# Expert feed-forward loop: weight splitting divided into up and down halves with their own semaphores, and hidden-unit work taken within its own expert on the scalar, vector and pool engines

A Trainium2 kernel in raw Bass, reviewed for correctness before it was run.

## The reference

~~~python
import numpy as np
import jax
import jax.numpy as jnp
def _softmax(x, axis=-1):
    return jax.nn.softmax(x, axis=axis)
def _gelu(x):
    return jax.nn.gelu(x, approximate=True)
def _silu(x):
    return jax.nn.silu(x)
def _sigmoid(x):
    return jax.nn.sigmoid(x)
def _layernorm(x, axis=-1, eps=1e-05):
    m = jnp.mean(x, axis=axis, keepdims=True)
    v = jnp.var(x, axis=axis, keepdims=True)
    return (x - m) / jnp.sqrt(v + eps)
def _scatter_add(tgt, idx, src, axis=0):
    return tgt.at[idx].add(src)
def _segment_sum(src, seg, n):
    return jax.ops.segment_sum(src, seg, n)
kernel_name = 'mk_seq_postln_d1_jaxref_r8_69b791'
def setup_inputs(seed: int=0):
    np.random.seed(seed)
    _w = jnp.asarray
    def _L0_attn_setup():
        import jax, jax.numpy as jnp
        import numpy as np
        B, T, C = (1, 256, 256)
        N_HEADS, N_KV_HEADS = (32, 8)
        D_HEAD = C // N_HEADS
        WINDOW = 64
        ROPE_BASE = 10000.0
        def _rope_tables(seq_len, d_head, dtype):
            inv_freq = 1.0 / ROPE_BASE ** (jnp.arange(0, d_head, 2, dtype=jnp.float32) / d_head)
            t = jnp.arange(seq_len, dtype=jnp.float32)
            freqs = t[:, None] * inv_freq[None, :]
            emb = jnp.concatenate([freqs, freqs], axis=-1)
            return (jnp.cos(emb).astype(dtype), jnp.sin(emb).astype(dtype))
        def _rotate_half(u):
            d = u.shape[-1]
            return jnp.concatenate([-u[..., d // 2:], u[..., :d // 2]], axis=-1)
        key = jax.random.key(seed)
        ks = jax.random.split(key, 5)
        s = 0.02
        return {'x': jax.random.normal(ks[0], (B, T, C), dtype=jnp.float32), 'wq': jax.random.normal(ks[1], (C, N_HEADS * D_HEAD), dtype=jnp.float32) * s, 'wk': jax.random.normal(ks[2], (C, N_KV_HEADS * D_HEAD), dtype=jnp.float32) * s, 'wv': jax.random.normal(ks[3], (C, N_KV_HEADS * D_HEAD), dtype=jnp.float32) * s, 'wo': jax.random.normal(ks[4], (N_HEADS * D_HEAD, C), dtype=jnp.float32) * s}
    _L0_attn_in = _L0_attn_setup()
    def _L0_ffn_setup():
        import jax, jax.numpy as jnp
        import numpy as np
        ALPHA = 1.702
        LIMIT = 7.0
        TOP_K = 4
        B, S, H = (1, 128, 256)
        E, D = (16, 256)
        key = jax.random.key(seed)
        ks = jax.random.split(key, 7)
        s = 0.02
        return {'hidden_states': jax.random.normal(ks[0], (B, S, H), dtype=jnp.float32), 'router_weight': jax.random.normal(ks[1], (E, H), dtype=jnp.float32) * s, 'router_bias': jax.random.normal(ks[2], (E,), dtype=jnp.float32) * s, 'gate_up_proj': jax.random.normal(ks[3], (E, H, 2 * D), dtype=jnp.float32) * s, 'gate_up_proj_bias': jax.random.normal(ks[4], (E, 2 * D), dtype=jnp.float32) * s, 'down_proj': jax.random.normal(ks[5], (E, D, H), dtype=jnp.float32) * s, 'down_proj_bias': jax.random.normal(ks[6], (E, H), dtype=jnp.float32) * s}
    _L0_ffn_in = _L0_ffn_setup()
    _d = {'L0_attn_x': _L0_attn_in['x'], 'L0_attn_wq': _L0_attn_in['wq'], 'L0_attn_wk': _L0_attn_in['wk'], 'L0_attn_wv': _L0_attn_in['wv'], 'L0_attn_wo': _L0_attn_in['wo'], 'L0_ffn_router_weight': _L0_ffn_in['router_weight'], 'L0_ffn_router_bias': _L0_ffn_in['router_bias'], 'L0_ffn_gate_up_proj': _L0_ffn_in['gate_up_proj'], 'L0_ffn_gate_up_proj_bias': _L0_ffn_in['gate_up_proj_bias'], 'L0_ffn_down_proj': _L0_ffn_in['down_proj'], 'L0_ffn_down_proj_bias': _L0_ffn_in['down_proj_bias']}
    _x0 = _d['L0_attn_x']
    _d['L0_attn_x'] = jax.random.normal(jax.random.fold_in(jax.random.key(seed), 1), (1, 1024, 256), dtype=_x0.dtype)
    del _x0
    return _d
def reference(L0_attn_x, L0_attn_wq, L0_attn_wk, L0_attn_wv, L0_attn_wo, L0_ffn_router_weight, L0_ffn_router_bias, L0_ffn_gate_up_proj, L0_ffn_gate_up_proj_bias, L0_ffn_down_proj, L0_ffn_down_proj_bias):
    def _L0_attn_ref(x, wq, wk, wv, wo):
        import jax, jax.numpy as jnp
        import numpy as np
        B, T, C = (1, 256, 256)
        N_HEADS, N_KV_HEADS = (32, 8)
        D_HEAD = C // N_HEADS
        WINDOW = 64
        ROPE_BASE = 10000.0
        def _rope_tables(seq_len, d_head, dtype):
            inv_freq = 1.0 / ROPE_BASE ** (jnp.arange(0, d_head, 2, dtype=jnp.float32) / d_head)
            t = jnp.arange(seq_len, dtype=jnp.float32)
            freqs = t[:, None] * inv_freq[None, :]
            emb = jnp.concatenate([freqs, freqs], axis=-1)
            return (jnp.cos(emb).astype(dtype), jnp.sin(emb).astype(dtype))
        def _rotate_half(u):
            d = u.shape[-1]
            return jnp.concatenate([-u[..., d // 2:], u[..., :d // 2]], axis=-1)
        b, t, c = x.shape
        n_rep = N_HEADS // N_KV_HEADS
        q = (x @ wq).reshape(b, t, N_HEADS, D_HEAD)
        k = (x @ wk).reshape(b, t, N_KV_HEADS, D_HEAD)
        v = (x @ wv).reshape(b, t, N_KV_HEADS, D_HEAD)
        cos, sin = _rope_tables(t, D_HEAD, x.dtype)
        cos = cos[None, :, None, :]
        sin = sin[None, :, None, :]
        q = q * cos + _rotate_half(q) * sin
        k = k * cos + _rotate_half(k) * sin
        k = jnp.repeat(k, n_rep, axis=2)
        v = jnp.repeat(v, n_rep, axis=2)
        scale = 1.0 / np.sqrt(D_HEAD)
        scores = jnp.einsum('bqhd,bkhd->bhqk', q, k) * scale
        qi = jnp.arange(t)[:, None]
        ki = jnp.arange(t)[None, :]
        allowed = (ki <= qi) & (qi - ki <= WINDOW)
        scores = jnp.where(allowed[None, None, :, :], scores, -jnp.inf)
        attn = jax.nn.softmax(scores, axis=-1)
        out = jnp.einsum('bhqk,bkhd->bqhd', attn, v).reshape(b, t, N_HEADS * D_HEAD)
        return out @ wo
    def _L0_ffn_ref(hidden_states, router_weight, router_bias, gate_up_proj, gate_up_proj_bias, down_proj, down_proj_bias):
        import jax, jax.numpy as jnp
        import numpy as np
        ALPHA = 1.702
        LIMIT = 7.0
        TOP_K = 4
        B, S, H = (1, 128, 256)
        E, D = (16, 256)
        batch, seq, hdim = hidden_states.shape
        x = hidden_states.reshape(-1, hdim)
        T = x.shape[0]
        logits = x @ router_weight.T + router_bias
        top_val, top_idx = jax.lax.top_k(logits, TOP_K)
        top_val = jax.nn.softmax(top_val, axis=-1)
        router_scores = jnp.zeros_like(logits).at[jnp.arange(T)[:, None], top_idx].set(top_val)
        gate_up = jnp.einsum('th,ehd->etd', x, gate_up_proj) + gate_up_proj_bias[:, None, :]
        gate = gate_up[..., ::2]
        up = gate_up[..., 1::2]
        gate = jnp.minimum(gate, LIMIT)
        up = jnp.clip(up, -LIMIT, LIMIT)
        glu = gate * jax.nn.sigmoid(gate * ALPHA)
        out = jnp.einsum('etd,edh->eth', (up + 1.0) * glu, down_proj) + down_proj_bias[:, None, :]
        out = out * router_scores.T[:, :, None]
        out = out.sum(axis=0)
        return out.reshape(batch, seq, hdim)
    x = L0_attn_x
    x = _layernorm(x + _L0_attn_ref(x, L0_attn_wq, L0_attn_wk, L0_attn_wv, L0_attn_wo), axis=-1)
    x = _layernorm(x + _L0_ffn_ref(x, L0_ffn_router_weight, L0_ffn_router_bias, L0_ffn_gate_up_proj, L0_ffn_gate_up_proj_bias, L0_ffn_down_proj, L0_ffn_down_proj_bias), axis=-1)
    return x
_drawn_inputs = setup_inputs
def setup_inputs(seed=0):
    import zlib
    import numpy as np
    out = dict(_drawn_inputs(seed))
    spreads = {}
    factors = {'L0_attn_wq': 8.0,
     'L0_attn_wk': 8.0,
     'L0_attn_wv': 3.794,
     'L0_attn_wo': 4.004,
     'L0_ffn_router_bias': 8.0,
     'L0_ffn_gate_up_proj_bias': 26.827,
     'L0_ffn_down_proj_bias': 5.555}
    for name, (base, spread) in spreads.items():
        noise = np.random.default_rng([zlib.crc32(name.encode()), seed]).standard_normal(out[name].shape)
        drawn = base * np.exp(spread * noise) if base else spread * noise
        out[name] = jnp.asarray(drawn.astype(out[name].dtype))
    for name, factor in factors.items():
        out[name] = (out[name] * factor).astype(out[name].dtype)
    return out
~~~

## The kernel before

This version passed the check below.

Parts that the change does not touch are left out, as marked.

~~~python
from contextlib import ExitStack
import numpy as np
import concourse.bass as bass
from concourse import mybir
ALU = mybir.AluOpType
ACT = mybir.ActivationFunctionType
AX = mybir.AxisListType
F32 = mybir.dt.float32
F32R = mybir.dt.float32r
BF16 = mybir.dt.bfloat16
I32 = mybir.dt.int32
U32 = mybir.dt.uint32
T, C = 1024, 256
HEADS, KV, DH = 32, 8, 8
WINDOW = 64
REP = HEADS // KV
P = 128
TILES = T // P
Q = 64
CC = C // P
FEAT = 32
GRP = 4
HALVES = KV // GRP
ROW_NEGMAX = 3 * DH
ROW_PAD = 3 * DH + 2
NEG = -1e30
E, D, TOPK = 16, 256, 4
ALPHA, LIMIT = 1.702, 7.0
EPS = 1e-5
ROOT_STEPS = 4
QKV = C + 2 * KV * DH
QK_HEADS = HEADS + KV
# ... lines 33 to 35 left out
def constants():
# ... lines 37 to 44 left out
    mask_q = np.tile(np.concatenate([mask, mask], 0), (1, GRP))
    mask_k = np.tile(mask.T, (1, 8))
# ... lines 47 to 55 left out
    small = np.concatenate([group, key_pad, lo_row, np.tile(np.arange(E, dtype=np.float32), (P, 1))], 1)
# ... lines 57 to 61 left out
def build(nc, a, out):
    with ExitStack() as ctx:
        def sb(name, shape, dt=F32):
            return ctx.enter_context(nc.sbuf_tensor(name, shape, dt))
        def sem(name):
            return ctx.enter_context(nc.semaphore(name))
# ... lines 68 to 95 left out
        up_b = sb("up_b", [P, E, 4])
        w_up = [sb(f"w_up{i}", [P, CC, 2 * D]) for i in range(2)]
        w_up_hi = [sb(f"w_up_hi{i}", [P, CC, 2 * D], F32R) for i in range(2)]
        w_up_lo = [sb(f"w_up_lo{i}", [P, CC, 2 * D], F32R) for i in range(2)]
        w_dn = [sb(f"w_dn{i}", [P, CC, C]) for i in range(2)]
        w_dn_hi = [sb(f"w_dn_hi{i}", [P, CC, C], F32R) for i in range(2)]
        w_dn_lo = [sb(f"w_dn_lo{i}", [P, CC, C], F32R) for i in range(2)]
        shared = ctx.enter_context(ExitStack())
        def sb(name, shape, dt=F32):
            return shared.enter_context(nc.sbuf_tensor(name, shape, dt))
# ... lines 106 to 135 left out
        bank = [ctx.enter_context(nc.psum_tensor(f"bank{i}", [P, 512], F32)) for i in range(8)]
# ... lines 137 to 148 left out
        def sb(name, shape, dt=F32):
            return ctx.enter_context(nc.sbuf_tensor(name, shape, dt))
        scores_e = sb("scores_e", [P, TILES, E])
        top_val = sb("top_val", [P, TILES, 8])
        top_idx = sb("top_idx", [P, TILES, 8], U32)
        top_idx_f = sb("top_idx_f", [P, TILES, 8])
        top_rel = sb("top_rel", [P, TILES, TOPK])
        top_exp = sb("top_exp", [P, TILES, TOPK])
        top_sum = sb("top_sum", [P, TILES])
        top_inv = sb("top_inv", [P, TILES])
        top_w = sb("top_w", [P, TILES, TOPK])
        top_hot = sb("top_hot", [P, TILES, TOPK, E])
        top_hot_w = sb("top_hot_w", [P, TILES, TOPK, E])
        scores_t = sb("scores_t", [E, T])
        gate = [sb(f"gate{i}", [P, 512]) for i in range(2)]
        up = [sb(f"up{i}", [P, 512]) for i in range(2)]
        up1 = [sb(f"up1_{i}", [P, 512]) for i in range(2)]
        glu = [sb(f"glu{i}", [P, 512]) for i in range(2)]
        hid = [sb(f"hid{i}", [P, 512]) for i in range(2)]
        hid_hi = [sb(f"hid_hi{i}", [P, CC, 512], F32R) for i in range(2)]
        hid_lo = [sb(f"hid_lo{i}", [P, CC, 512], F32R) for i in range(2)]
        acc = sb("acc", [P, TILES, C])
        out_stats = sb("out_stats", [P, TILES, 6])
        out_mv = sb("out_mv", [P, TILES, 2])
        out_var = sb("out_var", [P, TILES])
        out_rstd = sb("out_rstd", [P, TILES])
        for n in ("bias_in", "w_in0", "w_in1", "w_hi_ready", "w_ready", "gu_free", "gu_done", "gate_ready", "up_ready",
                  "up1_ready", "glu_ready", "hid_ready", "hid_hi_ready", "hid_lo_ready", "hid_free", "y_done", "y_free",
                  "top_done", "top_rel_ready", "top_exp_ready", "top_sum_ready", "top_inv_ready", "top_w_ready",
                  "top_idx_f_ready", "hot_ready", "hot_w_ready", "scores_ready", "scores_transposed", "scores_t_ready",
                  "bias_done", "acc_ready", "out_stats_ready", "out_mv_ready", "out_var_ready", "out_rstd_ready", "out_ready", "stored"):
            s[n] = sem(n)
        def experts(eng, expert):
            expert(0, 0, 0, first=True)
            with eng.Fori(0, E // 2 - 1) as i:
                expert(2 * i + 1, i, 1)
                expert(2 * i + 2, i + 1, 0)
            expert(E - 1, E // 2 - 1, 1, last=True)
        def ffn_sync(sp):
            sp.dma_start(down_b[:, :], a["down_b"]).then_inc(s["bias_in"], 16)
            sp.dma_start(up_b[:, :, :], a["up_b"]).then_inc(s["bias_in"], 16)
            def load(e, k):
                sp.dma_start(w_up[k][:, :, :], a["w_up"].rearrange("e (c p) n -> p e c n", p=P)[:, bass.ds(e, 1), :, :]
                             .rearrange("p o c n -> p (o c) n")).then_inc(s[f"w_in{k}"], 16)
                sp.dma_start(w_dn[k][:, :, :], a["w_dn"].rearrange("e (c p) n -> p e c n", p=P)[:, bass.ds(e, 1), :, :]
                             .rearrange("p o c n -> p (o c) n")).then_inc(s[f"w_in{k}"], 16)
            load(0, 0)
            load(1, 1)
            with sp.Fori(1, E // 2) as i:
                for k in range(2):
                    sp.wait_ge(s["w_ready"], 2 * i + k - 1)
                    load(2 * i + k, k)
            out_t = out.rearrange("b (t p) c -> p (b t) c", p=P)
            for c in range(2):
                sp.wait_ge(s["out_ready"], 4 * c + 4)
                sp.dma_start(out_t[:, 4 * c:4 * c + 4, :], z_res[:, 4 * c:4 * c + 4, :]).then_inc(s["stored"], 16)
            sp.wait_ge(s["stored"], 32)
        def ffn_tensor(pe):
            def unit(e, k, c, h):
                n = 4 * e + 2 * c + h
                if c == 0 and h == 0:
                    pe.wait_ge(s["w_ready"], e + 1)
                pe.wait_ge(s["gu_free"], n + 1)
                for m in range(2):
                    w0 = m * D + h * P
                    i = 0
                    for kc in range(CC):
                        for w, z in ((w_up_hi, zT_hi), (w_up_lo, zT_hi), (w_up_hi, zT_lo)):
                            mm = pe.matmul(bank[2 * h + m][:, :], w[k][:, kc, w0:w0 + P], z[:, kc, c * 512:(c + 1) * 512],
                                           start=i == 0, stop=i == 3 * CC - 1)
                            i += 1
                mm.then_inc(s["gu_done"], 1)
            def down(e, k, c):
                pe.wait_ge(s["hid_lo_ready"], 4 * e + 2 * c + 2)
                for pair in range(2):
                    pe.wait_ge(s["y_free"], 4 * e + 2 * c + pair + 1)
                    for tile in range(2):
                        t0 = (2 * pair + tile) * P
                        i = 0
                        for h in range(CC):
                            for x, w in ((hid_hi, w_dn_hi), (hid_lo, w_dn_hi), (hid_hi, w_dn_lo)):
                                mm = pe.matmul(bank[4 + 2 * c + pair][:, tile * C:(tile + 1) * C], x[c][:, h, t0:t0 + P],
                                               w[k][:, h, :], start=i == 0, stop=i == 3 * CC - 1)
                                i += 1
                    mm.then_inc(s["y_done"], 1)
            def score_bias():
                pe.wait_ge(s["scores_ready"], 1)
                pe.wait_ge(s["bias_in"], 32)
                for t in range(TILES):
                    m = pe.transpose(bank[4 + t // 4][0:E, t % 4 * P:(t % 4 + 1) * P], scores_e[:, t, :], ident[:, :])
                m.then_inc(s["scores_transposed"], 1)
                pe.wait_ge(s["scores_t_ready"], 1)
                for b in (6, 7, 4, 5):
                    for tile in range(2):
                        t = 2 * ((b - 6) % 4) + tile
                        m = pe.matmul(bank[b][:, tile * C:(tile + 1) * C], scores_t[:, t * P:(t + 1) * P], down_b[:, :],
                                      start=True, stop=True)
                    m.then_inc(s["bias_done"], 1)
            def expert(e, i, k, first=False, last=False):
                unit(e, k, 0, 0)
                unit(e, k, 0, 1)
                if first:
                    score_bias()
                else:
                    down(e - 1, 1 - k, 1)
                unit(e, k, 1, 0)
                unit(e, k, 1, 1)
                down(e, k, 0)
            pe.wait_ge(s["zT_lo_ready"], TILES)
            experts(pe, expert)
            down(E - 1, 1, 1)
        def ffn_scalar(act):
            def gelu(e, c, h, first):
                n = 4 * e + 2 * c + h
                act.wait_ge(s["gate_ready"], n + 1)
                if not (first and c == 0):
                    act.wait_ge(s["hid_ready"], n - 1)
                act.activation(glu[h][:, :], gate[h][:, :], ACT.Gelu_apprx_sigmoid).then_inc(s["glu_ready"], 1)
            def hi_of_hidden(e, c, h):
                n = 4 * e + 2 * c + h
                act.wait_ge(s["hid_ready"], n + 1)
                if not (isinstance(e, int) and e == 0):
                    act.wait_ge(s["y_done"], 4 * (e - 1) + 2 * c + 2)
                act.activation(hid_hi[c][:, h, :], hid[h][:, :], ACT.Copy).then_inc(s["hid_hi_ready"], 1)
            def split(e, i, k, early=False):
                act.wait_ge(s[f"w_in{k}"], 32 * i + 32)
                if not early:
                    act.wait_ge(s["y_done"], 4 * (e - 1))
                act.activation(w_up_hi[k][:, :, :], w_up[k][:, :, :], ACT.Copy)
                act.activation(w_dn_hi[k][:, :, :], w_dn[k][:, :, :], ACT.Copy).then_inc(s["w_hi_ready"], 1)
            def expert(e, i, k, first=False, last=False):
                gelu(e, 0, 0, first)
                if not first:
                    hi_of_hidden(e - 1, 1, 1)
                gelu(e, 0, 1, first)
                hi_of_hidden(e, 0, 0)
                gelu(e, 1, 0, first)
                hi_of_hidden(e, 0, 1)
                gelu(e, 1, 1, first)
                hi_of_hidden(e, 1, 0)
                if not last:
                    split(e + 1, i + k, 1 - k, first)
            split(0, 0, 0, True)
            act.wait_ge(s["top_rel_ready"], 1)
            act.activation(top_exp[:, :, :], top_rel[:, :, :], ACT.Exp).then_inc(s["top_exp_ready"], 1)
            act.wait_ge(s["scores_transposed"], 1)
            for h in range(2):
                m = act.activation(scores_t[:, h * 512:(h + 1) * 512], bank[4 + h][0:E, :], ACT.Copy)
            m.then_inc(s["scores_t_ready"], 1)
            experts(act, expert)
            hi_of_hidden(E - 1, 1, 1)
        def ffn_vector(dve):
            def route_weights():
                dve.wait_ge(s["logits_ready"], TILES)
                for t in range(TILES):
                    dve.max(top_val[:, t, :], logits[:, t, :]).then_inc(s["top_done"], 1)
                dve.wait_ge(s["top_done"], TILES)
                for t in range(TILES):
                    dve.max_index(top_idx[:, t, :], top_val[:, t, :], logits[:, t, :]).then_inc(s["top_done"], 1)
                dve.tensor_tensor(top_rel[:, :, :], top_val[:, :, 0:TOPK],
                                  top_val[:, :, 0:1].broadcast_to([P, TILES, TOPK]), ALU.subtract).then_inc(s["top_rel_ready"], 1)
                dve.wait_ge(s["top_done"], 2 * TILES)
                dve.tensor_copy(top_idx_f[:, :, :], top_idx[:, :, :]).then_inc(s["top_idx_f_ready"], 1)
                dve.wait_ge(s["top_idx_f_ready"], 1)
                for r in range(TOPK):
                    m = dve.tensor_tensor(top_hot[:, :, r, :],
                                          expert_no.rearrange("p (o e) -> p o e", o=1).broadcast_to([P, TILES, E]),
                                          top_idx_f[:, :, r:r + 1].broadcast_to([P, TILES, E]), ALU.is_equal)
                m.then_inc(s["hot_ready"], 1)
                dve.wait_ge(s["top_exp_ready"], 1)
                dve.tensor_reduce(top_sum[:, :], top_exp[:, :, :], AX.X, ALU.add).then_inc(s["top_sum_ready"], 1)
                dve.wait_ge(s["top_sum_ready"], 1)
                dve.reciprocal(top_inv[:, :], top_sum[:, :]).then_inc(s["top_inv_ready"], 1)
                dve.wait_ge(s["top_inv_ready"], 1)
                dve.tensor_tensor(top_w[:, :, :], top_exp[:, :, :],
                                  top_inv[:, :].rearrange("p (t o) -> p t o", o=1).broadcast_to([P, TILES, TOPK]), ALU.mult
                                  ).then_inc(s["top_w_ready"], 1)
# ... lines 326 to 334 left out
            def start_acc():
# ... lines 336 to 342 left out
                dve.sem_inc(s["y_free"], 4)
            def gate_up(e, c, h, first):
                n = 4 * e + 2 * c + h
                dve.wait_ge(s["gu_done"], n + 1)
                if not (first and c == 0):
                    dve.wait_ge(s["glu_ready"], n - 1)
                dve.tensor_scalar(gate[h][:, :], bank[2 * h][:, :], up_b[:, bass.ds(e, 1), h:h + 1].rearrange("p o b -> p (o b)"),
                                  LIMIT, ALU.add, ALU.min).then_inc(s["gate_ready"], 1)
                dve.tensor_scalar(up[h][:, :], bank[2 * h + 1][:, :], up_b[:, bass.ds(e, 1), 2 + h:3 + h].rearrange("p o b -> p (o b)"),
                                  LIMIT, ALU.add, ALU.min).then_inc(s["gu_free"], 1)
                dve.wait_ge(s["gu_free"], n + 3)
                dve.tensor_scalar(up1[h][:, :], up[h][:, :], -LIMIT, 1.0, ALU.max, ALU.add).then_inc(s["up1_ready"], 1)
            def hidden(e, c, h, first=False):
                n = 4 * e + 2 * c + h
                dve.wait_ge(s["glu_ready"], n + 1)
                dve.wait_ge(s["up1_ready"], n + 1)
                if not (first and c == 0):
                    dve.wait_ge(s["hid_lo_ready"], n - 1)
                dve.tensor_tensor(hid[h][:, :], up1[h][:, :], glu[h][:, :], ALU.mult).then_inc(s["hid_ready"], 1)
            def accumulate(e, c):
                for pair in range(2):
                    m = 4 * e + 2 * c + pair
                    dve.wait_ge(s["y_done"], m + 1)
                    dve.wait_ge(s["acc_ready"], m + 1)
                    for tile in range(2):
                        t = 4 * c + 2 * pair + tile
                        i = dve.scalar_tensor_tensor(acc[:, t, :], bank[4 + 2 * c + pair][:, tile * C:(tile + 1) * C],
                                                     scores_e[:, t, bass.ds(e, 1)], acc[:, t, :], ALU.mult, ALU.add)
                    i.then_inc(s["acc_ready"], 1)
                    dve.wait_ge(s["acc_ready"], m + 5)
                    dve.sem_inc(s["y_free"], 1)
            def expert(e, i, k, first=False, last=False):
                gate_up(e, 0, 0, first)
                if not first:
                    hidden(e - 1, 1, 1)
                    accumulate(e - 1, 0)
                gate_up(e, 0, 1, first)
                hidden(e, 0, 0, first)
                if first:
                    start_acc()
                gate_up(e, 1, 0, first)
                hidden(e, 0, 1, first)
                if not first:
                    accumulate(e - 1, 1)
                gate_up(e, 1, 1, first)
                hidden(e, 1, 0, first)
            def finish(c):
                t0 = 4 * c
                for t in range(t0, t0 + 4):
                    dve.bn_stats(out_stats[:, t, :], acc[:, t, :]).then_inc(s["out_stats_ready"], 1)
                dve.wait_ge(s["out_stats_ready"], t0 + 4)
                for t in range(t0, t0 + 4):
                    dve.bn_aggr(out_mv[:, t, :], out_stats[:, t, :]).then_inc(s["out_mv_ready"], 1)
            def apply(c):
                dve.wait_ge(s["out_rstd_ready"], c + 1)
                for t in range(4 * c, 4 * c + 4):
                    dve.tensor_scalar(z_res[:, t, :], acc[:, t, :], out_mv[:, t, 0:1], out_rstd[:, t:t + 1],
                                      ALU.subtract, ALU.mult).then_inc(s["out_ready"], 1)
            dve.sem_inc(s["gu_free"], 2)
            route_weights()
            experts(dve, expert)
            hidden(E - 1, 1, 1)
            accumulate(E - 1, 0)
            finish(0)
            accumulate(E - 1, 1)
            finish(1)
            apply(0)
            apply(1)
        def ffn_gpsimd(pool):
            def lo_of_hidden(e, c, h):
                n = 4 * e + 2 * c + h
                pool.wait_ge(s["hid_hi_ready"], n + 1)
                pool.tensor_tensor(hid_lo[c][:, h, :], hid[h][:, :], hid_hi[c][:, h, :].bitcast(F32), ALU.subtract
                                   ).then_inc(s["hid_lo_ready"], 1)
            def split(e, k):
                pool.wait_ge(s["w_hi_ready"], e + 1)
                pool.tensor_tensor(w_up_lo[k][:, :, :], w_up[k][:, :, :], w_up_hi[k][:, :, :].bitcast(F32), ALU.subtract)
                pool.tensor_tensor(w_dn_lo[k][:, :, :], w_dn[k][:, :, :], w_dn_hi[k][:, :, :].bitcast(F32), ALU.subtract
                                   ).then_inc(s["w_ready"], 1)
            def expert(e, i, k, first=False, last=False):
                if not first:
                    lo_of_hidden(e - 1, 1, 1)
                lo_of_hidden(e, 0, 0)
                lo_of_hidden(e, 0, 1)
                lo_of_hidden(e, 1, 0)
                if not last:
                    split(e + 1, 1 - k)
            def roots(c):
                t = slice(4 * c, 4 * c + 4)
                pool.wait_ge(s["out_mv_ready"], 4 * c + 4)
                pool.tensor_tensor(out_var[:, t], out_mv[:, t, 1], c_eps.broadcast_to([P, 4]), ALU.add
                                   ).then_inc(s["out_var_ready"], 1)
                pool.wait_ge(s["out_var_ready"], c + 1)
                pool.tensor_tensor(out_rstd[:, t], out_var[:, t], c_minus_half.broadcast_to([P, 4]), ALU.pow
                                   ).then_inc(s["out_rstd_ready"], 1)
            split(0, 0)
            experts(pool, expert)
            lo_of_hidden(E - 1, 1, 1)
            roots(0)
            roots(1)
        block = ctx.enter_context(nc.Block())
        def iterations(eng, head, iteration):
            head()
            iteration(0, 0, 0, has_route=False)
            with eng.Fori(0, TILES // 2 - 1) as i:
                iteration(2 * i + 1, i, 1)
                iteration(2 * i + 2, i + 1, 0)
            iteration(TILES - 1, TILES // 2 - 1, 1, has_front=False)
        @block.sync
        def _(sp):
            def load_tile(t, p):
                sp.dma_start(xT[p][:, :, :], a["x_t"].rearrange("(c p) (t n) -> p t c n", p=P, n=P)[:, t, :, :]
                             ).then_inc(s[f"xT_in{p}"], 16)
            load_tile(0, 0)
            sp.dma_start(w_qkv[:, :, :], a["w_qkv"].rearrange("(c p) n -> p c n", p=P)).then_inc(s["qkv_w_in"], 16)
            sp.dma_start(rope[:, :, :], a["c_rope"]).then_inc(s["consts_in"], 16)
            sp.dma_start(small[:, :], a["c_small"]).then_inc(s["consts_in"], 16)
            sp.dma_start(qk_const[:, :, :], a["c_qk"]).then_inc(s["consts_in"], 16)
            load_tile(1, 1)
            sp.dma_start(ident[:, :], a["c_ident"]).then_inc(s["consts_in"], 16)
            sp.dma_start(mask_f[:, :, :], a["c_mask"].rearrange("m p n -> p m n")).then_inc(s["consts_in"], 16)
            sp.dma_start(w_o[:, :, :], a["w_o"].rearrange("(j p) n -> p j n", p=P)).then_inc(s["o_w_in"], 16)
            sp.dma_start(x_res[:, :, :], a["x"].rearrange("(t p) c -> p t c", p=P)).then_inc(s["x_in"], 16)
            sp.dma_start(router[:, :, :], a["router_t"].rearrange("(c p) e -> p c e", p=P)).then_inc(s["router_in"], 16)
# ... lines 467 to 473 left out
        def _(pe):
# ... lines 475 to 495 left out
            def scores_for_max(t, p, n, early):
                qt, h, pp = n // 4, n // 2 % 2, n % 2
                if n == 0:
                    pe.wait_ge(s["q_t_ready"], 2 * t + 2)
                    pe.wait_ge(s["k_t_ready"], t + 1)
                    pe.wait_ge(s["k_lead_ready"], t + 1)
                if not (early and n < 2):
                    pe.wait_ge(s["max_done"], 8 * t + n - 1)
                b = b_s1[n % 2]
                pe.matmul(b[:, :], ident_b[:, :], mask[:, 0, :], start=True, stop=False)
                j = h * REP + 2 * pp
                pe.matmul(b[:, :], q_t[p][:, qt, j:j + 2, :].rearrange("p j q -> p (j q)"),
                          k_t[p][:, h * GRP:(h + 1) * GRP, qt * Q:qt * Q + P], start=False, stop=True
                          ).then_inc(s["s1_done"], 1)
            def transpose_max(t):
# ... lines 511 to 517 left out
            def scores(t, p, n, early):
                qt, h, gp = n // 4, n // 2 % 2, n % 2
                if n == 0:
                    pe.wait_ge(s["q_max_ready"], 2 * t + 2)
                if not (early and n < 2):
                    pe.wait_ge(s["exp_done"], 8 * t + n - 1)
                b = b_s2[n % 2]
                pe.matmul(b[:, :], ident_b[:, :], mask[:, 1, :], start=True, stop=False)
                for g in range(2):
                    m = pe.matmul(b[:, g * 256:(g + 1) * 256], k_t[p][:, h * GRP + 2 * gp + g, qt * Q:qt * Q + P],
                                  q_max[p][:, qt, h * REP:(h + 1) * REP, :], start=False, stop=g == 1)
                m.then_inc(s["s2_done"], 1)
            def values(t, p, n, early):
                qt, h, gp = n // 4, n // 2 % 2, n % 2
                if n == 0:
                    pe.wait_ge(s["v_ready"], t + 1)
                if n % 4 == 0 and not (early and n == 0):
                    pe.wait_ge(s["o_tok_ready"], 2 * t + qt)
                pe.wait_ge(s["exp_done"], 8 * t + n + 1)
                v = (v_lead, v_own)[qt][p]
                for g in range(2):
                    r = (2 * gp + g) * FEAT
                    m = pe.matmul(b_o[r:r + FEAT, h * 256:(h + 1) * 256], v[:, h * GRP + 2 * gp + g, :],
                                  probs[n % 4][:, g * 256:(g + 1) * 256], start=True, stop=True)
                m.then_inc(s["pv_done"], 1)
            def out_proj(t):
# ... lines 544 to 552 left out
            def route(t):
                pe.wait_ge(s["zT_hi_ready"], t + 1)
                for c in range(CC):
                    pe.matmul(b_mix[:, 0:E], zT_own[:, c, :], router[:, c, :], start=c == 0, stop=False)
                pe.matmul(b_mix[:, 0:E], ones_row[:, :], router_b[:, :], start=False, stop=True
                          ).then_inc(s["logits_done"], 1)
            def head():
# ... lines 560 to 563 left out
                for n in range(8):
                    scores_for_max(0, 0, n, True)
                transpose_max(0)
                pe.wait_ge(s["w_o_ready"], 1)
                pe.wait_ge(s["router_in"], 32)
            def iteration(t, half_t, p, has_route=True, has_front=True):
                early = not has_route
                if has_front:
# ... lines 572 to 583 left out
                for n in range(3, 8):
# ... lines 585 to 587 left out
                    if has_front:
                        scores_for_max(t + 1, 1 - p, n - 3, False)
                if has_route:
                    if has_front:
                        pe.wait_ge(s["k_t_ready"], t + 2)
                    transpose_z(t - 1, 1 - p)
                if has_front:
                    for n in range(5, 8):
                        scores_for_max(t + 1, 1 - p, n, False)
                        if n == 5 and has_route:
                            route(t - 1)
                elif has_route:
# ... lines 600 to 614 left out
        def _(act):
            def v_copies(t, p, early):
# ... lines 617 to 619 left out
                v = b_mix[:, C + KV * DH:QKV].rearrange("p (k d) -> p k d", d=DH)
                act.activation(v_own[p][:, :, 0:DH], v, ACT.Copy)
                act.activation(v_lead[p][Q:P, :, 0:DH], v[0:Q], ACT.Copy).then_inc(s["v_psum_read"], 1)
            def q_copies(t, p):
                for h in range(HALVES):
                    act.wait_ge(s["q_transposed"], 2 * t + h + 1)
                    act.activation(q_t[p][:, :, h * REP:(h + 1) * REP, :],
                                   b_qt[h][:, :].rearrange("p (j s q) -> p s j q", j=REP, s=2), ACT.Copy
                                   ).then_inc(s["q_t_ready"], 1)
            def exponentials(t, n, early):
                act.wait_ge(s["s2_done"], 8 * t + n + 1)
                if not (early and n < 4):
                    act.wait_ge(s["pv_done"], 8 * t + n - 3)
                act.activation(probs[n % 4][:, :], b_s2[n % 2][:, :], ACT.Exp, scale=float(DH) ** -0.5
# ... lines 634 to 639 left out
            def o_copy(t, qt, early):
                act.wait_ge(s["o_back_ready"], 2 * t + qt + 1)
                if not early and qt == 0:
                    act.wait_ge(s["attn_done"], t)
                act.activation(o_t[:, :, qt * Q:(qt + 1) * Q], o_back[qt][:, :].rearrange("p (j q) -> p j q", q=Q), ACT.Copy
                               ).then_inc(s["o_t_ready"], 1)
            def z_copies(t):
                act.wait_ge(s["z_transposed"], t + 1)
                zp = b_mix[:, 0:C].rearrange("p (c n) -> p c n", c=CC)
                act.activation(zT_own[:, :, :], zp, ACT.Copy).then_inc(s["zT_own_ready"], 1)
                act.activation(zT_hi[:, :, bass.ts(t, P)], zp, ACT.Copy).then_inc(s["zT_hi_ready"], 1)
            def logits_copy(t):
                act.wait_ge(s["logits_done"], t + 1)
                act.activation(logits[:, bass.ds(t, 1), :], b_mix[:, 0:E].rearrange("p (o e) -> p o e", o=1), ACT.Copy
                               ).then_inc(s["logits_ready"], 1)
            def front_v(t, p, first, early):
                v_copies(t, p, early)
                if not first:
                    act.wait_ge(s["v_psum_read"], t + 1)
                act.activation(v_lead[p][0:Q, :, 0:DH], (v_own[1 - p] if not first else v_zero)[Q:P, :, 0:DH], ACT.Copy
                               ).then_inc(s["v_ready"], 1)
            v_zero = v_own[1]
            def head():
                act.wait_ge(s["presets_v"], 1)
                front_v(0, 0, True, True)
                q_copies(0, 0)
            def iteration(t, half_t, p, has_route=True, has_front=True):
                early = not has_route
                exponentials(t, 0, early)
                exponentials(t, 1, early)
                if has_front:
                    front_v(t + 1, 1 - p, False, early)
                for n in range(2, 5):
                    exponentials(t, n, early)
# ... lines 674 to 688 left out
        def _(dve):
            def rope_qk(t, p, early):
# ... lines 691 to 710 left out
                dve.tensor_tensor(parts[:, 0:HEADS, 2 * DH:3 * DH], roped[:, 0:HEADS, :],
                                  parts[:, 0:HEADS, 0:DH].bitcast(F32), ALU.subtract)
                dve.tensor_tensor(parts[:, HEADS:QK_HEADS, DH:2 * DH], roped[:, HEADS:QK_HEADS, :],
                                  parts[:, HEADS:QK_HEADS, 0:DH].bitcast(F32), ALU.subtract).then_inc(s["qk_lo_ready"], 1)
            def k_copies(t, p, early):
                dve.wait_ge(s["k_transposed"], t + 1)
# ... lines 717 to 725 left out
            def row_max(t, n):
                dve.wait_ge(s["s1_done"], 8 * t + n + 1)
                dve.tensor_reduce(neg_max[:, n, :], b_s1[n % 2][:, :].rearrange("p (g k) -> p g k", g=GRP),
                                  AX.X, ALU.max, negate=True).then_inc(s["max_done"], 1)
            def max_parts(t, first):
                dve.wait_ge(s["max_done"], 8 * t + 8)
# ... lines 732 to 736 left out
                dve.tensor_tensor(max_rows[:, :, :, ROW_NEGMAX + 1:ROW_NEGMAX + 2],
                                  neg_max[:, :, :].rearrange("p n (g o) -> p n g o", o=1),
                                  max_rows[:, :, :, ROW_NEGMAX:ROW_NEGMAX + 1].bitcast(F32), ALU.subtract
                                  ).then_inc(s["max_rows_ready"], 1)
            def add_max(t, p, early):
                for h in range(HALVES):
                    dve.wait_ge(s["max_transposed"], 2 * t + h + 1)
                    if not early and h == 0:
                        dve.wait_ge(s["s2_done"], 8 * (t - 1))
                    dve.tensor_tensor(q_max[p][:, :, h * REP:(h + 1) * REP, :],
# ... lines 747 to 749 left out
            def normalise(t, qt, first):
# ... lines 751 to 762 left out
                dve.wait_ge(s["o_hi_ready"], n + 1)
                dve.tensor_tensor(o_parts[:, :, DH:2 * DH], o_norm[:, :, :], o_parts[:, :, 0:DH].bitcast(F32), ALU.subtract
                                  ).then_inc(s["o_parts_ready"], 1)
                dve.wait_ge(s["o_parts_ready"], n + 1)
# ... lines 767 to 780 left out
            def setup():
                dve.wait_ge(s["qkv_w_in"], 16)
                dve.tensor_copy(w_qkv_hi[:, :, :], w_qkv[:, :, :]).then_inc(s["w_qkv_hi_ready"], 1)
                dve.wait_ge(s["w_qkv_hi_ready"], 1)
                dve.tensor_tensor(w_qkv_lo[:, :, :], w_qkv[:, :, :], w_qkv_hi[:, :, :].bitcast(F32), ALU.subtract
                                  ).then_inc(s["w_qkv_ready"], 1)
                dve.wait_ge(s["consts_in"], 80)
# ... lines 788 to 797 left out
            def head():
                setup()
                rope_qk(0, 0, True)
                setup_late()
                k_copies(0, 0, True)
                for n in range(8):
                    row_max(0, n)
                max_parts(0, True)
                add_max(0, 0, True)
            def iteration(t, half_t, p, has_route=True, has_front=True):
                first = not has_route
                if has_front:
# ... lines 810 to 812 left out
                if has_front:
                    for n in range(8):
                        row_max(t + 1, n)
                        if n == 4:
                            normalise(t, 1, first)
                    max_parts(t + 1, False)
                else:
                    normalise(t, 1, first)
# ... lines 821 to 826 left out
        def _(pool):
            def copy(to, from_, shape):
                return pool.tensor_tensor(to, from_, c_one.rearrange("p (a b) -> p a b", a=1).broadcast_to(shape), ALU.mult)
            def split_x(t, half_t, p, early):
# ... lines 831 to 834 left out
                pool.wait_ge(s["xT_hi_ready"], t + 1)
                pool.tensor_tensor(xT_lo[p][:, :, :], xT[p][:, :, :], xT_hi[p][:, :, :].bitcast(F32), ALU.subtract
                                   ).then_inc(s["xT_ready"], 1)
            def duplicate_hi(t, p, early):
# ... lines 839 to 851 left out
            def root(t):
# ... lines 853 to 856 left out
                pool.wait_ge(s["mean_var_ready"], t + 1)
                if not (isinstance(t, int) and t == 0):
                    pool.wait_ge(s["z_ready"], t)
                step(1, var_eps[:, :], mean_var[:, 1:2], c_eps, ALU.add)
# ... lines 861 to 863 left out
            def lo_of_z(t):
                pool.wait_ge(s["zT_hi_ready"], t + 1)
                pool.tensor_tensor(zT_lo[:, :, bass.ts(t, P)], zT_own[:, :, :], zT_hi[:, :, bass.ts(t, P)].bitcast(F32),
                                   ALU.subtract).then_inc(s["zT_lo_ready"], 1)
            def head():
                pool.memset(ones_row[:, :], 1.0)
# ... lines 870 to 875 left out
                pool.wait_ge(s["presets"], 1)
                split_x(0, 0, 0, True)
                for v in (*v_lead, *v_own):
                    m = pool.memset(v[:, :, DH:DH + 1], 1.0)
# ... lines 880 to 884 left out
                pool.tensor_copy(k_t[0][:, :, 0:WINDOW],
                                 key_pad.rearrange("p (k o) -> p k o", o=1).broadcast_to([P, KV, WINDOW])
                                 ).then_inc(s["k_lead_ready"], 1)
                duplicate_hi(0, 0, True)
            def iteration(t, half_t, p, has_route=True, has_front=True):
                first = not has_route
                if has_front:
# ... lines 892 to 900 left out
_INPUTS = ("x", "x_t", "w_qkv", "w_o", "router_t", "router_b", "w_up", "w_dn", "up_b", "down_b",
           "c_rope", "c_ident", "c_mask", "c_small", "c_qk")
def kernel(L0_attn_x, L0_attn_wq, L0_attn_wk, L0_attn_wv, L0_attn_wo, L0_ffn_router_weight, L0_ffn_router_bias,
# ... lines 904 to 914 left out
    arrays = {
        "x": x, "x_t": x.T, "w_qkv": np.concatenate([wq, np.asarray(L0_attn_wk), np.asarray(L0_attn_wv)], 1),
        "w_o": wo3.reshape(HALVES * REP * P, C), "router_t": np.asarray(L0_ffn_router_weight).T,
        "router_b": np.asarray(L0_ffn_router_bias)[None, :], "w_up": gu, "w_dn": np.asarray(L0_ffn_down_proj),
        "up_b": gub, "down_b": np.asarray(L0_ffn_down_proj_bias), **constants(),
    }
    nc = bacc.Bacc("TRN2", target_bir_lowering=False, num_devices=1)
    arrays = {n: np.ascontiguousarray(arrays[n]) for n in _INPUTS}
    aps = {n: nc.dram_tensor("in_" + n, v.shape, mybir.dt.from_np(v.dtype), kind="ExternalInput").ap() for n, v in arrays.items()}
    out = nc.dram_tensor("out", (1, T, C), F32, kind="ExternalOutput").ap()
# ... lines 925 to 928 left out
~~~

## The change

The high/low split of each expert's weights becomes two steps, one for the gate/up matrix and one for the down matrix, each with its own semaphores. The tensor engine can then start an expert's gate/up matmuls as soon as that half is ready, and waits for the down half only before `down(e, k, 0)`. The splits for the next expert move earlier in the body, after the first and second hidden blocks. The one-block skew between `gate_up` and `hidden` is dropped, so the scalar, vector and pool engines finish all four hidden blocks of an expert inside that expert and need no leftover hidden-block call after the loop.

~~~diff
--- before.py
+++ after.py
@@ -171,9 +171,9 @@
         out_stats = sb("out_stats", [P, TILES, 6])
         out_mv = sb("out_mv", [P, TILES, 2])
         out_var = sb("out_var", [P, TILES])
         out_rstd = sb("out_rstd", [P, TILES])
-        for n in ("bias_in", "w_in0", "w_in1", "w_hi_ready", "w_ready", "gu_free", "gu_done", "gate_ready", "up_ready",
+        for n in ("bias_in", "w_in0", "w_in1", "w_up_hi_ready", "w_dn_hi_ready", "w_up_ready", "w_ready", "gu_free", "gu_done", "gate_ready", "up_ready",
                   "up1_ready", "glu_ready", "hid_ready", "hid_hi_ready", "hid_lo_ready", "hid_free", "y_done", "y_free",
                   "top_done", "top_rel_ready", "top_exp_ready", "top_sum_ready", "top_inv_ready", "top_w_ready",
                   "top_idx_f_ready", "hot_ready", "hot_w_ready", "scores_ready", "scores_transposed", "scores_t_ready",
                   "bias_done", "acc_ready", "out_stats_ready", "out_mv_ready", "out_var_ready", "out_rstd_ready", "out_ready", "stored"):
@@ -206,9 +206,9 @@
         def ffn_tensor(pe):
             def unit(e, k, c, h):
                 n = 4 * e + 2 * c + h
                 if c == 0 and h == 0:
-                    pe.wait_ge(s["w_ready"], e + 1)
+                    pe.wait_ge(s["w_up_ready"], e + 1)
                 pe.wait_ge(s["gu_free"], n + 1)
                 for m in range(2):
                     w0 = m * D + h * P
                     i = 0
@@ -218,8 +218,10 @@
                                            start=i == 0, stop=i == 3 * CC - 1)
                             i += 1
                 mm.then_inc(s["gu_done"], 1)
             def down(e, k, c):
+                if c == 0:
+                    pe.wait_ge(s["w_ready"], e + 1)
                 pe.wait_ge(s["hid_lo_ready"], 4 * e + 2 * c + 2)
                 for pair in range(2):
                     pe.wait_ge(s["y_free"], 4 * e + 2 * c + pair + 1)
                     for tile in range(2):
@@ -269,35 +271,35 @@
                 act.wait_ge(s["hid_ready"], n + 1)
                 if not (isinstance(e, int) and e == 0):
                     act.wait_ge(s["y_done"], 4 * (e - 1) + 2 * c + 2)
                 act.activation(hid_hi[c][:, h, :], hid[h][:, :], ACT.Copy).then_inc(s["hid_hi_ready"], 1)
-            def split(e, i, k, early=False):
+            def split_up(e, i, k, early=False):
                 act.wait_ge(s[f"w_in{k}"], 32 * i + 32)
                 if not early:
+                    act.wait_ge(s["gu_done"], 4 * (e - 1))
+                act.activation(w_up_hi[k][:, :, :], w_up[k][:, :, :], ACT.Copy).then_inc(s["w_up_hi_ready"], 1)
+            def split_down(e, k, early=False):
+                if not early:
                     act.wait_ge(s["y_done"], 4 * (e - 1))
-                act.activation(w_up_hi[k][:, :, :], w_up[k][:, :, :], ACT.Copy)
-                act.activation(w_dn_hi[k][:, :, :], w_dn[k][:, :, :], ACT.Copy).then_inc(s["w_hi_ready"], 1)
+                act.activation(w_dn_hi[k][:, :, :], w_dn[k][:, :, :], ACT.Copy).then_inc(s["w_dn_hi_ready"], 1)
             def expert(e, i, k, first=False, last=False):
-                gelu(e, 0, 0, first)
-                if not first:
-                    hi_of_hidden(e - 1, 1, 1)
-                gelu(e, 0, 1, first)
-                hi_of_hidden(e, 0, 0)
-                gelu(e, 1, 0, first)
-                hi_of_hidden(e, 0, 1)
-                gelu(e, 1, 1, first)
-                hi_of_hidden(e, 1, 0)
-                if not last:
-                    split(e + 1, i + k, 1 - k, first)
-            split(0, 0, 0, True)
+                for c in range(2):
+                    for h in range(2):
+                        gelu(e, c, h, first)
+                        hi_of_hidden(e, c, h)
+                        if not last and (c, h) == (0, 0):
+                            split_up(e + 1, i + k, 1 - k, first)
+                        if not last and (c, h) == (0, 1):
+                            split_down(e + 1, 1 - k, first)
+            split_up(0, 0, 0, True)
+            split_down(0, 0, True)
             act.wait_ge(s["top_rel_ready"], 1)
             act.activation(top_exp[:, :, :], top_rel[:, :, :], ACT.Exp).then_inc(s["top_exp_ready"], 1)
             act.wait_ge(s["scores_transposed"], 1)
             for h in range(2):
                 m = act.activation(scores_t[:, h * 512:(h + 1) * 512], bank[4 + h][0:E, :], ACT.Copy)
             m.then_inc(s["scores_t_ready"], 1)
             experts(act, expert)
-            hi_of_hidden(E - 1, 1, 1)
         def ffn_vector(dve):
             def route_weights():
                 dve.wait_ge(s["logits_ready"], TILES)
                 for t in range(TILES):
@@ -371,22 +373,16 @@
                     i.then_inc(s["acc_ready"], 1)
                     dve.wait_ge(s["acc_ready"], m + 5)
                     dve.sem_inc(s["y_free"], 1)
             def expert(e, i, k, first=False, last=False):
-                gate_up(e, 0, 0, first)
-                if not first:
-                    hidden(e - 1, 1, 1)
-                    accumulate(e - 1, 0)
-                gate_up(e, 0, 1, first)
-                hidden(e, 0, 0, first)
-                if first:
-                    start_acc()
-                gate_up(e, 1, 0, first)
-                hidden(e, 0, 1, first)
-                if not first:
-                    accumulate(e - 1, 1)
-                gate_up(e, 1, 1, first)
-                hidden(e, 1, 0, first)
+                for c in range(2):
+                    for h in range(2):
+                        gate_up(e, c, h, first)
+                        hidden(e, c, h, first)
+                        if h == 0 and not first:
+                            accumulate(e - 1, c)
+                        if first and (c, h) == (0, 1):
+                            start_acc()
             def finish(c):
                 t0 = 4 * c
                 for t in range(t0, t0 + 4):
                     dve.bn_stats(out_stats[:, t, :], acc[:, t, :]).then_inc(s["out_stats_ready"], 1)
@@ -400,9 +396,8 @@
                                       ALU.subtract, ALU.mult).then_inc(s["out_ready"], 1)
             dve.sem_inc(s["gu_free"], 2)
             route_weights()
             experts(dve, expert)
-            hidden(E - 1, 1, 1)
             accumulate(E - 1, 0)
             finish(0)
             accumulate(E - 1, 1)
             finish(1)
@@ -413,32 +408,35 @@
                 n = 4 * e + 2 * c + h
                 pool.wait_ge(s["hid_hi_ready"], n + 1)
                 pool.tensor_tensor(hid_lo[c][:, h, :], hid[h][:, :], hid_hi[c][:, h, :].bitcast(F32), ALU.subtract
                                    ).then_inc(s["hid_lo_ready"], 1)
-            def split(e, k):
-                pool.wait_ge(s["w_hi_ready"], e + 1)
-                pool.tensor_tensor(w_up_lo[k][:, :, :], w_up[k][:, :, :], w_up_hi[k][:, :, :].bitcast(F32), ALU.subtract)
+            def split_up(e, k):
+                pool.wait_ge(s["w_up_hi_ready"], e + 1)
+                pool.tensor_tensor(w_up_lo[k][:, :, :], w_up[k][:, :, :], w_up_hi[k][:, :, :].bitcast(F32), ALU.subtract
+                                   ).then_inc(s["w_up_ready"], 1)
+            def split_down(e, k):
+                pool.wait_ge(s["w_dn_hi_ready"], e + 1)
                 pool.tensor_tensor(w_dn_lo[k][:, :, :], w_dn[k][:, :, :], w_dn_hi[k][:, :, :].bitcast(F32), ALU.subtract
                                    ).then_inc(s["w_ready"], 1)
             def expert(e, i, k, first=False, last=False):
-                if not first:
-                    lo_of_hidden(e - 1, 1, 1)
-                lo_of_hidden(e, 0, 0)
-                lo_of_hidden(e, 0, 1)
-                lo_of_hidden(e, 1, 0)
-                if not last:
-                    split(e + 1, 1 - k)
+                for c in range(2):
+                    for h in range(2):
+                        lo_of_hidden(e, c, h)
+                        if not last and (c, h) == (0, 0):
+                            split_up(e + 1, 1 - k)
+                        if not last and (c, h) == (0, 1):
+                            split_down(e + 1, 1 - k)
             def roots(c):
                 t = slice(4 * c, 4 * c + 4)
                 pool.wait_ge(s["out_mv_ready"], 4 * c + 4)
                 pool.tensor_tensor(out_var[:, t], out_mv[:, t, 1], c_eps.broadcast_to([P, 4]), ALU.add
                                    ).then_inc(s["out_var_ready"], 1)
                 pool.wait_ge(s["out_var_ready"], c + 1)
                 pool.tensor_tensor(out_rstd[:, t], out_var[:, t], c_minus_half.broadcast_to([P, 4]), ALU.pow
                                    ).then_inc(s["out_rstd_ready"], 1)
-            split(0, 0)
+            split_up(0, 0)
+            split_down(0, 0)
             experts(pool, expert)
-            lo_of_hidden(E - 1, 1, 1)
             roots(0)
             roots(1)
         block = ctx.enter_context(nc.Block())
         def iterations(eng, head, iteration):
~~~

## The check

The check is the build for the chip, then a run in the instruction-level simulator with its race detector on. The run must end, and the outputs must be finite and agree with the reference within bounds. The ways it can end:

A. it passes
B. a data race: two accesses to the same memory (SBUF, PSUM or DRAM) that nothing orders, a PSUM bank conflict among them
C. a semaphore race: a wait that different increments can meet, or an increment or clear that is not ordered with a wait and can change what the wait sees
D. deadlock or hang: instructions wait on each other for ever, whether the build finds the cycle, the simulator stops, or the run times out
E. NaN or inf turns up in an output or on the way
F. wrong values: finite, but they differ from the reference by more than the check allows
G. a read of memory that was never written or still holds another tile's data, or an access out of bounds
H. the build refuses the kernel: no space, an operand or instruction that the hardware rules do not allow, or a check of the builder such as low-precision accumulation
I. the chip stops the program with an error

## The review, before the run

Notation: block n = 4e + 2c + h; e' is the expert being split, e = e' - 1 the expert whose body calls the split.

**Reuse of `w_up_hi`/`w_up_lo` (highest risk).** The scalar engine now overwrites `w_up_hi[k]` after `act.wait_ge(s["gu_done"], 4 * (e - 1))`, with e the split expert. The buffer's last readers are the units of e'-2. `gu_done` rises once per unit, so 4(e'-1) means every unit through e'-2 has ended. The pool writes `w_up_lo` after `w_up_hi_ready`, so it inherits that order. Expert 1 skips the wait, and its buffer has no earlier reader.

**Reuse of `w_dn_hi`/`w_dn_lo`.** `split_down` waits `y_done` 4(e'-1). `down(e'-2, ., 1)` brings `y_done` to 4(e'-2)+4, the same number. Safe.

**Readiness.** Unit (0,0) of e waits `w_up_ready` e+1. `down(e,k,0)` waits `w_ready` e+1, and `down(e,k,1)` follows it on the same engine. Each of the two semaphores has one pool increment per expert.

**Weight loads.** The load of e' waits `w_ready` e'-1, so the pool has ended `split_down(e'-2)`, which follows `split_up(e'-2)` in pool order. The old code relied on the same in-order completion, since its first subtraction carried no increment. `split_down` has no `w_in` wait, but it follows `split_up` on the scalar engine, whose wait for 32*i+32 covers both DMAs. The arguments `i + k, 1 - k` are unchanged: expert 2i+1 asks for load i+1 on buffer 0, and expert 2i+2 asks for load i+1 on buffer 1.

**Deadlock (the place deserving least trust).** `split_down(e+1)` stalls the scalar engine before `gelu(e,1,0)` until `y_done` reaches 4e, that is, until `down(e-1,1)` ends.
- The tensor engine runs that after unit (e,0,1) and before unit (e,1,0).
- It needs `hid_lo_ready` 4e, which comes from the pool's previous expert.
- It needs `y_free` through 4e, given by `accumulate(e-2,1)` in the vector engine's expert e-1, or by `start_acc` when e=1.
- None of these waits on scalar work after the stall.

Other chains:
- `hi_of_hidden(e,0,h)` needs `down(e-1,0)`, issued before unit (e,0,0).
- `accumulate(e-1,0)` provides the `y_free` for `down(e,0)`, and runs after `hidden(e,0,0)`.
- `hidden(e+1,0,0)` needs `hid_lo_ready` 4e+3. The pool gives it after `split_down(e+1)`, which is not blocked.
- The round trip gate, gelu, hidden, high part, low part is serial, with no back edge.

**First expert.** `score_bias` needs units 0 and 1, `scores_ready` and `scores_t_ready`. The scalar engine makes `scores_t` before entering `experts`. `start_acc` now follows `hidden(0,0,1)`, which needs those units and, through the scalar engine's wait for `scores_transposed`, the transposes in `score_bias`. `down(0,0)` then finds `y_free` 4.

**Last expert.** Hidden blocks reach 64 inside the loop. The removed tail calls would have been duplicates. `down(E-1,1,1)` waits `hid_lo_ready` 64, which is met.

**Double buffers.** `gate` is guarded by `glu_ready` n-1, `glu` by `hid_ready` n-1, and `hid` by `hid_lo_ready` n-1. `up1` is reused after `hidden(n-2)`, whose read the vector engine's own wait for `gu_free` n+3 covers. `hid_hi[c]` and `hid_lo[c]` wait for `down(e-1,c)` through `y_done` 4(e-1)+2c+2. All still hold in the new order.

**PSUM.** Unit n reuses banks 2h and 2h+1 after `gu_free` n+1, which is the `up` read of n-2. Banks 4 to 7 are guarded by `y_free`/`y_done`. No accumulation flag changes.

**Attention boundary.** The first unit still waits `zT_lo_ready` and a chain from the pool back to the scalar engine's first split. That split is assumed to follow the scalar attention work in program order; some of those lines are left out. Overlaid hidden buffers are first written after `gu_done`.

**Build and numerics.** There are two more semaphores net, out of the 256 on the core, of which some are reserved. Shapes, dtypes, operations and accumulation order per expert are the same. No uninitialised read is added.

Chances: A 92%, B 3%, C 1%, D 2%, E 0.3%, F 0.7%, G 0.3%, H 0.5%, I 0.2%.

Forecast: A.

## The result

The version passed the check.

## Which parts matter

Each of these was run through the same check:

- the change without its part at lines 210 to 222 (from `pe.wait_ge(s["w_ready"], e + 1)`) of the kernel before: passed the check

## Why

Write e for the expert whose loop body is running. Its body splits the weights of e+1 into the buffer that expert e-1 used.

**Down weights, the line that carries the most.** `split_down(e+1)` overwrites `w_dn_hi[1-k]`. The last reader of that buffer is `down(e-1, 1-k, 1)`, which the tensor engine issues after unit (e,0,1) and before unit (e,1,0). At this point the scalar engine has passed `hi_of_hidden(e,0,1)`, which needs from the tensor engine nothing later than unit (e,0,1) and `y_done` 4(e-1)+2. So of the waits printed, only `act.wait_ge(s["y_done"], 4 * (e - 1))`, which is 4e for expert e+1, orders the write after `down(e-1,1)`.

In the old body the split came after `gelu(e, 1, 1, first)`, which depends on unit (e,1,1). That unit is issued after `down(e-1,1)`, so the old place already gave this order. Moving the split made the wait necessary. Giving `split_down` the `gu_done` threshold of `split_up` would have let it write `w_dn_hi` while the matmuls read it (not run).

**Up weights.** `split_up(e+1)` waits for `gu_done` 4e. It also follows `gelu(e,0,0)`, which needs unit (e,0,0), issued after every unit of e-1. The position alone gives the same order.

**No cycle at the new stall.** In scalar order, `split_down(e+1)` stands before `gelu(e,1,0)`. It waits for `down(e-1,1)` on the tensor engine. That needs `hid_lo_ready` 4e, from the pool's body of e-1, and `y_free` up to 4e, which is 4 from `start_acc` plus 4(e-1) increments from `accumulate`, the last in the vector engine's body of e-1. No scalar work after the stall is needed. A threshold one expert higher would need `down(e,1)`, hence hidden blocks that the stalled engine still had to make: a deadlock (not run).

**Loads.** The load of expert e' waits for `w_ready` e'-1. That semaphore still sits on the `w_dn_lo` subtraction, the pool's last read of the pair of staging buffers. Had the loader been moved to `w_up_ready`, the DMA could overwrite `w_dn` while it was still being split (not run). `split_down` has no `w_in` wait, but `split_up` before it waits for 32*i+32, which covers both DMAs.

**Tensor-engine waits.** The run without the part at lines 210 to 222 passed: the single `w_ready` wait stays at unit (e,0,0) and `down` has none. The stricter wait is met, because `split_down(e)` lies in the body of e-1 and needs nothing from the tensor engine later than `down(e-2,1)`, issued before unit (e-1,1,0). So the finer waits can let units start earlier; with the stricter wait in their place, the rest passed without them.

The new wait in `down` also looks implied: the pool issues `split_down(e)` before `lo_of_hidden(e,0,1)`, whose increment makes `hid_lo_ready` 4e+2. Removing only that wait was not run.

**Hidden blocks.** All 64 are now made inside the expert bodies, so the three tail calls had to go. A remaining `hi_of_hidden(E - 1, 1, 1)` would rewrite `hid_hi[1]` with nothing to hold it back from `down(E-1,1,1)`, which reads it (not run).

**Not settled.** The other waits were not removed one by one, so which of them the detector needs rests on this trace. Neither run shows whether the new order is faster.

## On a chip

No chip run is shown. The pool's `w_ready` stands for both subtractions when a load reuses `w_up`; the Trainium skill's GPSIMD Engine Reference says each core takes its own partitions in order and that completion needs all eight cores, which supports this, but the outcome on a chip is untested. Speed and the accuracy of `Gelu_apprx_sigmoid` on a chip are also open.

## The review in hindsight

The forecast was right. The deciding step was the stall in `split_down`: the review counted `hid_lo_ready` 4e and `y_free` through 4e and found that "None of these waits on scalar work after the stall." The thresholds for buffer reuse were also right.

The ranking was weaker. "Reuse of `w_up_hi`/`w_up_lo` (highest risk)" put first a place where the order already follows from position, since `split_up(e+1)` comes after `gelu(e,0,0)`. The down weights got two sentences and "Safe", although the move left the `y_done` wait as the only printed line between `split_down(e+1)` and `down(e-1,1)`. Comparing the old place, after `gelu(e, 1, 1, first)`, with the new one shows this.

The review also presented the new `w_ready` wait in `down` as the guard of readiness without asking what else gives that order. Pool program order up to `hid_lo_ready` 4e+2 seems to give it already. The run with the tensor-engine part left out passed with one earlier `w_ready` wait, so it does not test this.

## What to carry to other kernels

When a buffer refill moves earlier in a loop, list what its old position ordered by itself, and check that an explicit wait now covers each such reader. When one ready semaphore is divided in two, keep the one that frees the staging buffers on the last read, check that every other read of them is ordered before it, and see that every consumer waits for its own half or for something ordered after it. The run that kept the single later wait passed here, so a finer wait of this kind, where a stricter one could stand in its place, can be a matter of when work starts and need not be what keeps the values right.
